# A change to a kernel

A Trainium2 kernel in raw Bass. Each change is traced through the code before it is run; then its result is given, and at the end why.

## The inputs

From the reference program:

~~~python
kernel_name = 'mk_sandwich_d1_jaxref_r8_baf5f8'
~~~

The reference program's inputs, by name, type and shape:

~~~text
L0_attn_x: float32 [4, 1024, 128]
L0_attn_w_qkv: float32 [384, 128]
L0_attn_w_out: float32 [128, 128]
L0_attn_sorf_signs: float32 [16, 4, 3, 64]
L0_attn_sorf_scales: float32 [16, 4, 64]
L0_ffn_gate_w: float32 [8, 128]
L0_ffn_gate_b: float32 [8]
L0_ffn_w1: float32 [8, 128, 512]
L0_ffn_b1: float32 [8, 512]
L0_ffn_w2: float32 [8, 512, 128]
L0_ffn_b2: float32 [8, 128]
~~~

## The kernel

This version passes the check below. Parts that the changes do not touch are left out, as marked.

~~~python
from contextlib import ExitStack
import numpy as np
import concourse.bass as bass
from concourse import mybir
F32 = mybir.dt.float32
F16 = mybir.dt.float16
I32 = mybir.dt.int32
U32 = mybir.dt.uint32
ALU = mybir.AluOpType
ACT = mybir.ActivationFunctionType
AX = mybir.AxisListType
P = 128
NC, L, E = 4, 1024, 128
NT = L // P
CH = 4
NH, D, M = 16, 8, 32
HG = P // M
NG = NH // HG
# ... lines 19 to 22 left out
SLOTS = 4
NX, HID = 8, 512
# ... lines 25 to 40 stand in the diff
POOL_SPLITS = (
    (((SUB, 0),), ((LOW, 0),), ((SUB, 1),), ((LOW, 1),), ((LOW, 2), (SUB, 2)), ((LOW, 3), (LOW, 4))),
# ... lines 43 to 45 left out
GROUPS = (0, 2 * NT), (2 * NT, NT), (3 * NT, NT)
def bc(ap, axis, n):
    shape = list(ap.shape)
    shape.insert(axis, n)
    return ap.unsqueeze(axis).to_broadcast(shape)
def sandwich_kernel(nc, x, wqk, wv, wo, sgn1, sgn2, sgn3, scl, gate_w, gate_b, w1, b1, w2, b2,
                    had, hadp, hmask, smask, cost, sint, out):
# ... lines 53 to 59 stand in the diff
            return ctx.enter_context(nc.sbuf_tensor(name, shape, dt))
        def sem(name):
            return ctx.enter_context(nc.semaphore(name))
        bank = [ctx.enter_context(nc.psum_tensor(f"bank{i}", [P, 512], F32)) for i in range(8)]
        T_BANK, V_BANK, Z_BANK, S_BANK = bank[0], bank[1], bank[2], bank[3]
        QK_BANK, PHI_BANK = bank[4:6], bank[6:8]
        RT_BANK = V_BANK, QK_BANK[0], V_BANK, QK_BANK[1]
        LAST_BANK = PHI_BANK[0]
# ... lines 68 to 71 left out
        ident = sb("ident", [P, P])
# ... lines 73 to 82 left out
        s1_sb, s2_sb, s3_sb = sb("s1_sb", [SP_, P]), sb("s2_sb", [SP_, NH]), sb("s3_sb", [SP_, NH])
        hm_sb = sb("hm_sb", [P, HG])
        early = qphi[:, :, :].rearrange("p g l -> p (g l)")
        scl_sb = early[:, 0:NH * M]
        u3 = early[0:SP_, 512:1024].rearrange("p (g s h x) -> p g s h x", g=NG, s=SLOTS, h=2)
        u1, u2 = early[0:SP_, 1024:1024 + P], early[0:SP_, 1024 + P:1024 + 2 * P]
        t3 = early[:, 1024 + 2 * P:1024 + 3 * P].rearrange("p (g m) -> p g m", g=NG)
        bst, mv = sb("bst", [P, 2, CH, 6]), sb("mv", [P, 2, CH, 2])
# ... lines 91 to 97 stand in the diff
        sq = sb("sq", [P, 2, 512])
        nrm = sb("nrm", [P, NT, 2, NH])
        ek = sb("ek", [P, NT, NH])
# ... lines 101 to 107 stand in the diff
        attT = sb("attT", [P, 2, 512])
        zst, zmv = sb("zst", [P, 2, CH, 6]), sb("zmv", [P, 2, CH, 2])
# ... lines 110 to 112 left out
        xn2 = sb("xn2", [P, RING, RW])
        x2T = sb("x2T", [P, 2, 512])
        w1h, w1l = sb("w1h", [P, NX, HID], F16), sb("w1l", [P, NX, HID], F16)
        w2s = sb("w2s", [P, NX, HC, 2, E], F16)
        stage = xn2[:, 3 * NT:4 * NT, :].rearrange("p t w -> p (t w)")[:, 0:2 * HID].rearrange("p (a f) -> p a f", a=2)
# ... lines 118 to 120 left out
        b2_sb, b2_all = sb("b2_sb", [64, P]), sb("b2_all", [P, P], F16)
        b2_h = sb("b2_h", [64, P], F16)
        sel2 = sb("sel2", [P, NX], F16)
# ... lines 124 to 128 left out
        slot_u = sb("slot_u", [P, 2, TT], U32)
        tokens = lambda a: a.rearrange("p (t e) -> p t e", e=NX)
# ... lines 131 to 137 stand in the diff
        ones8, seg8, placed = (sb(n, [P, NX]) for n in ("ones8", "seg8", "placed"))
# ... lines 139 to 153 stand in the diff
        gew = wide[:, 512:512 + (NB - NA) * NX]
        taken = [0]
        def carve(a, b, dt=F32):
            words = a * b * (1 if dt == F32 else 2) // (1 if dt == F32 else 4)
# ... lines 158 to 172 stand in the diff
        zm, zb = sb("zm", [P, 2, CH]), sb("zb", [P, 2, CH])
        s = {k: sem(k) for k in (
            "route_const", "tail_words", "gates_sub", "gates_exp", "gates_ready", "masks", "ranked", "slots_ready", "bias_ready", "table", "pads_ready", "pads_set", "pads_land",
            "idx_ready", *(f"d_land{c}" for c in range(NC)), "xg_done", "xh_ready", "xg_copied", "h_done", "hi_ready", "lo_ready", "yp_ready",
            "y_done", "y_ready", "f_var", "f_rstd", "f_norm",
            "o_ready", *(f"{k}_land{i}" for k in "gs" for i in range(UN)),
# ... lines 179 to 188 left out
        S = type("Sems", (), s)
        block = ctx.enter_context(nc.Block())
        def expert_words(engine, n, expert_of):
            if n % UN == 0:
                engine.wait_ge(S.table, 1 if n < NA else 2)
# ... lines 194 to 199 left out
        def _(sp):
# ... lines 201 to 203 left out
            for dst, src in ((had_sb[:, :], had), (hadp_sb[:, :], hadp), (s2_sb[:, :], sgn2),
                             (s3_sb[:, :], sgn3), (s1_sb[:, :], sgn1.to_broadcast([SP_, P])),
                             (hm_sb[:, :], hmask), (scl_sb[:, :], scl.to_broadcast([P, NH * M]))):
                sp.dma_start(dst, src).then_inc(S.ld_set, 16)
# ... lines 208 to 210 left out
            for dst, src in ((wo_sb[:, :], wo), (sm_sb[:, :], smask), (gw_sb[:, :], gate_w),
                             (gw_row[:, :], gate_w[E - 1:E, :].to_broadcast([P, NX]))):
                sp.dma_start(dst, src).then_inc(S.ld_gate, 16)
# ... lines 214 to 216 left out
            for x in range(NX):
# ... lines 218 to 220 left out
                sp.dma_start(w_row, w1[x:x + 1, E - 1:E, :].rearrange("x p f -> (x p) f").to_broadcast([P, HID]))\
# ... lines 222 to 228 left out
                    sp.dma_start(gw_sb[E - 1:E, :], gate_b).then_inc(S.ld_gb, 16)
                sp.wait_ge(S.w_sub, x + 1)
# ... lines 231 to 260 stand in the diff
                        .then_inc(S.y_ld1 if q else S.y_ld0, 16)
            load(0, 0)
            load(1, 1)
            with sp.Fori(1, CHUNKS // 2) as pair:
                for q in range(2):
                    sp.wait_ge(S.y_ld1 if q else S.y_ld0, 32 * pair)
                    load(2 * pair + q, q)
            with sp.Fori(0, CHUNKS) as k:
                sp.wait_ge(S.o_ready, k + 1)
                sp.dma_start(out_d[:, bass.ds(CH * k, CH), :], y2[:, bass.ds(CH * k, CH), :]).then_inc(S.o_st, 16)
            sp.wait_ge(S.o_st, 16 * CHUNKS)
        @block.gpsimd
        def _(pool):
            own = [0]
            def settle(ins):
                ins.then_inc(S.pool_own, 1)
                own[0] += 1
                pool.wait_ge(S.pool_own, own[0])
            settle(pool.memset(ident[:, :], 0.0))
            settle(pool.affine_select(out=ident[:, :], in_=ident[:, :], compare_op=ALU.not_equal, fill=1.0,
                                      base=0, pattern=[[-1, P]], channel_multiplier=1))
            settle(pool.memset(mhalf[:, :], -0.5))
            pool.memset(s_sb[:, :], 0.0)
            pool.tensor_copy(ident16[:, :], ident[:, :]).then_inc(S.pool_const, 1)
            pool.memset(rot4[:, :, :, :, SLOTS - 1, :].rearrange("p t a g x -> p (t a g) x"), 0.0)\
                .then_inc(S.slot_zero, 1)
            def route_constants():
# ... lines 288 to 291 left out
                pool.affine_select(out=tri16[:, :], in_=tri16[:, :], compare_op=ALU.is_gt, fill=0.0,
                                   base=0, pattern=[[1, P]], channel_multiplier=-1)
                for at, n in ((0, 2 * NT), (2 * NT * NX, NT)):
                    pool.affine_select(out=fresh[:, at:at + n * NX], in_=fresh[:, at:at + n * NX],
                                       compare_op=ALU.not_equal, fill=0.0, base=0, pattern=[[0, NX], [1, n]],
                                       channel_multiplier=0)
                for half in range(2):
                    settle(pool.affine_select(out=sel2[:, :], in_=sel2[:, :], compare_op=ALU.not_equal,
                                              fill=1.0, base=-32 * half, channel_multiplier=1,
                                              pattern=[[-1, NX]]))
                for t, pattern, b, m in (
                        (tie, [[-1, NX]], NX, 0), (seg8, [[CAP, NX]], 0, 0), (placed, [[CAP, NX]], 0, 0),
# ... lines 304 to 312 stand in the diff
                pool.memset(xn2[:, at:at + last - first, E - 1:E].rearrange("p t o -> p (t o)"), 1.0)
                pool.iota(xn2[:, at:at + last - first, E:E + 1].rearrange("p t o -> p (t o)"),
# ... lines 315 to 323 stand in the diff
                    out=seg_d, out_offset=bass.IndirectOffsetOnAxis(ap=slot_u[:, k, t:t + 1], axis=0),
                    in_=xn2[:, t % RING, :], in_offset=None).then_inc(s[f"d_land{t // NT}"], 16)
# ... lines 326 to 329 left out
            def dispatch_some(n):
                for _ in range(n):
                    if waiting:
                        g, t, k = waiting.pop(0)
                        if t == GROUPS[g][0] and k == 0:
                            pool.wait_ge(S.slots_ready, g + 1)
# ... lines 336 to 339 left out
            def power(src, dst, h, have, value, done):
                pool.wait_ge(have, value)
                pool.tensor_tensor(dst[:, h, :], src[:, h, :], mhalf[:, :], ALU.pow).then_inc(done, 1)
            def add_rotated(c, p):
# ... lines 344 to 346 left out
                for h in range(2):
                    src = slice(h * E // 2, h * E // 2 + E // 2)
                    ins = pool.tensor_tensor(
# ... lines 350 to 355 left out
            def rot_low(c, p):
                pool.wait_ge(S.rh_ready, 4 * c + p + 1)
                parts = rot4[:, 2 * p:2 * p + 2, :, :, :, :].rearrange("p t a g s x -> p (t a g) s x")
                pool.tensor_tensor(parts[:, :, 1, :], rot[:, p % 2, :].rearrange("p (b x) -> p b x", x=2 * GH),
                                   parts[:, :, 0, :], ALU.subtract).then_inc(S.rl_ready, 1)
            def subtract_row(x):
                pool.wait_ge(S.ld_w0, 32 * x + 32)
                pool.tensor_tensor(stage[:, 0, :], stage[:, 0, :], w_row, ALU.subtract).then_inc(S.w_sub, 1)
            def split_low(j):
                x, second = j // 2, j % 2
                pool.wait_ge(S.h_split, j + 1)
                if second:
                    pool.tensor_tensor(w2s[:, x, :, 1, :], stage[:, 1, :].rearrange("p (c o) -> p c o", c=HC),
                                       w2s[:, x, :, 0, :], ALU.subtract).then_inc(S.l_split, 1)
# ... lines 370 to 372 left out
            def scale_v(c, h):
# ... lines 374 to 376 left out
                pool.tensor_tensor(
# ... lines 378 to 380 left out
                    ALU.mult).then_inc(S.vext_ready, 1)
            def step(c, prev, cur, nxt):
# ... lines 383 to 444 left out
                power(yvp, yr, h, S.y_var, 2 * NC - 1 + h, S.y_rstd)
# ... lines 446 to 460 stand in the diff
                pool.wait_ge(S.f_rstd, k + 1)
                pool.tensor_tensor(zb[:, q, :], zm[:, q, :], zr[:, q, :], ALU.mult).then_inc(S.f_bias, 1)
            def add_x2(k):
                pool.wait_ge(S.f_norm, k + 1)
                ts = bass.ds(CH * k, CH)
                pool.tensor_tensor(y2[:, ts, :], x2_sb[:, ts, :], y1[:, ts, :], ALU.add).then_inc(S.o_ready, 1)
            power_f(0, 0)
            power_f(1, 1)
            with pool.Fori(0, CHUNKS // 2 - 1) as pair:
# ... lines 470 to 475 left out
        def _(act):
            def split_high(j):
# ... lines 478 to 482 left out
                else:
                    act.activation(w1h[:, x, :], stage[:, 0, :], ACT.Copy).then_inc(S.h_split, 1)
            def copy(src, dst, have, value, done):
                act.wait_ge(have, value)
                act.activation(dst, src, ACT.Copy).then_inc(done, 1)
            def features_k(c, t):
                act.wait_ge(S.pk_done, NT * c + t + 1)
                act.activation(kphi[:, t, :], PHI_BANK[t % 2][:, :], ACT.Exp).then_inc(S.ek_done, 1)
# ... lines 491 to 508 left out
            def factors(c, h):
# ... lines 510 to 514 left out
                act.activation(ek[:, ts, :], nrm[:, ts, 1, :], ACT.Exp, scale=-0.5).then_inc(S.e_ready, 1)
# ... lines 516 to 527 left out
            def step(c, prev, cur, nxt):
# ... lines 529 to 601 left out
            step(-1, False, False, True)
            step(0, False, True, True)
            for c in range(1, NC - 1):
                step(c, True, True, True)
            step(NC - 1, True, True, False)
            step(NC, True, False, False)
            gate_exponents(2)
# ... lines 609 to 626 stand in the diff
                act.wait_ge(S.f_bias, k + 1)
                for t in range(CH):
                    at = bass.ds(CH * k + t, 1)
                    ins = act.activation(tile(y1, at), tile(y2, at), ACT.Identity, scale=zr[:, q, t:t + 1],
                                         bias=zb[:, q, t:t + 1])
                ins.then_inc(S.f_norm, 1)
            with act.Fori(0, CHUNKS // 2) as pair:
                for q in range(2):
                    normalise(2 * pair + q, q)
        @block.tensor
        def _(pe):
# ... lines 638 to 660 left out
            def rot_transposes(c, p, q):
                dst = RT_BANK[p][:, :].bitcast(F16)
                for g in range(NG):
                    for t in range(2):
                        at = 2 * P * g + P * t
# ... lines 666 to 674 left out
            def sums(c, t):
# ... lines 676 to 682 left out
                for g in range(NG):
                    ins = pe.matmul(S_BANK[:, W * g:W * g + W], kphi[:, t, P * g:P * g + P],
                                    vext[:, t, W * g:W * g + W], start=(t == 0 and g == 0), stop=(t == NT - 1),
                                    skip_group_check=True)
# ... lines 687 to 741 left out
            def rank(g):
                n, dst = GROUPS[g][1] * NX, RANK_BANK[g]
# ... lines 744 to 747 left out
                if g == 1:
                    pe.wait_ge(S.slots_ready, 1)
                pe.matmul(dst[:, 0:n], tri16[:, :], mask16[:, 0:n], start=True, stop=True,
                          skip_group_check=True)
                pe.matmul(dst[:, n:2 * n], ones16[:, :], mask16[:, 0:n], start=True, stop=True,
                          skip_group_check=True).then_inc(S.ranked, 1)
            def step(c, prev, cur, nxt):
# ... lines 755 to 853 left out
            step(-1, False, False, True)
            pe.wait_ge(S.sorf_ready, 1)
            step(0, False, True, True)
            for c in range(1, NC - 1):
                step(c, True, True, True)
            step(NC - 1, True, True, False)
            step(NC, True, False, False)
# ... lines 861 to 890 stand in the diff
            for n in range(NB + 2):
# ... lines 892 to 897 stand in the diff
                    second_layer(n - 2, expert_of[n - 2])
        @block.vector
        def _(dve):
            done = [0]
            base = [0]
# ... lines 903 to 905 left out
            def settle():
                dve.wait_ge(S.dve_done, base[0] + done[0])
            def statistics(tiles, st, m, v, h, ready, minus_mean=None):
# ... lines 909 to 920 left out
                dve.tensor_scalar(v[:, h, :], m[:, h, :, 1], LN_EPS, None, ALU.add).then_inc(ready, 1)
# ... lines 922 to 929 left out
            def rope(c, p):
# ... lines 931 to 939 left out
                for h in range(2):
                    dst, src = (b.rearrange("p (t a h f) -> p t a h f", t=2, a=2, h=2)[:, :, :, k]
                                for b, k in ((rs_[:, p % 2, :], h), (qk[:, :], 1 - h)))
                    ins = dve.tensor_tensor(dst, src, bc(sin_sb[:, 2 * p:2 * p + 2, h, :], 2, 2), ALU.mult)
                ins.then_inc(S.rope_read, 1)
            def squares(c, p):
                dve.wait_ge(S.sq_done, 4 * c + p + 1)
                dve.tensor_reduce(
                    nrm[:, 2 * p:2 * p + 2, :, :].rearrange("p t a (g h) -> p (t a g) h", g=NG),
                    sq[:, p % 2, :].rearrange("p (b s h i) -> p b h s i", s=2, h=HG, i=HALF),
                    AX.XY, ALU.add).then_inc(S.nrm_ready, 1)
            def mask_sums(c):
                dve.wait_ge(S.s_done, c + 1)
                dve.tensor_tensor(s_sb[:, :].rearrange("p (g w) -> p g w", g=NG)[:, :, 0:W],
                                  S_BANK[:, 0:NG * W].rearrange("p (g w) -> p g w", g=NG),
                                  bc(sm_sb[:, :], 1, NG), ALU.mult).then_inc(S.s_ready, 1)
            def divide(c, n):
# ... lines 957 to 970 left out
                dve.tensor_tensor(
                    att[:, 2 * n:2 * n + 2, :].rearrange("p t (h d) -> p (t h) d", d=D),
                    nu.rearrange("p t h d -> p (t h) d")[:, :, 0:D],
                    bc(d3.rearrange("p t h -> p (t h)"), 2, D), ALU.mult).then_inc(S.nu_read, 1)
# ... lines 975 to 977 left out
            def z_normalise(c, h, src=Z_BANK):
                dve.wait_ge(S.z_rstd, 2 * c + h + 1)
                for t, x2 in enumerate(x2_tiles(c, h)):
                    ins = dve.scalar_tensor_tensor(out=x2, in0=src[:, E * t:E * t + E], scalar=zr[:, h, t:t + 1],
# ... lines 982 to 999 left out
            def link(ins):
                mark(ins)
                settle()
# ... lines 1003 to 1009 left out
            def pick(g):
# ... lines 1011 to 1023 left out
                dve.tensor_tensor(mask16[:, 0:f], one1, one2, ALU.add).then_inc(S.masks, 1)
# ... lines 1025 to 1037 left out
            def place(g):
# ... lines 1039 to 1053 left out
                dve.tensor_copy(slot_u[:, :, ts], slots[:, :, 0:n]).then_inc(S.slots_ready, 1)
            def words(start, end):
                of_round = [ebp[:, UN * start + k:UN * end:UN] for k in range(UN)]
                word = of_round[UN - 1]
                for k in range(UN - 2, -1, -1):
                    dst = words_f[:, k % 2, start:end]
                    link(dve.scalar_tensor_tensor(out=dst, in0=word, scalar=float(NX), in1=of_round[k],
                                                  op0=ALU.mult, op1=ALU.add))
                    word = dst
                dve.tensor_copy(words_i[:, start:end], word).then_inc(S.table, 1)
            def by_block(a, n):
                return a[:, 0:n * NX].rearrange("p (b e) -> p b e", e=NX)
# ... lines 1066 to 1081 stand in the diff
                words(0, NA // UN)
            def late_blocks():
# ... lines 1084 to 1091 stand in the diff
                                              op0=ALU.max, op1=ALU.min))
# ... lines 1093 to 1117 stand in the diff
                dve.tensor_copy(b2_all[0:32, :], b2_sb[0:32, :])
                ins = dve.tensor_tensor(b2_all[32:64, :], b2_sb[32:64, :], b2_h[32:64, :], ALU.subtract)
                ins.then_inc(S.bias_ready, 1)
            def step(c, prev, cur, nxt):
                if prev and not nxt:
                    pick(0)
                if prev:
                    z_statistics(c - 1, 0)
                if prev and not nxt:
# ... lines 1127 to 1152 left out
                if prev:
# ... lines 1154 to 1158 left out
                if prev:
                    read_logits(c - 1, 0)
                    y_normalise(c - 1, 1)
# ... lines 1162 to 1169 stand in the diff
                if nxt:
# ... lines 1171 to 1175 left out
                if prev:
# ... lines 1177 to 1190 left out
            for a in range(2):
                ins = dve.tensor_tensor(by_head(u2[:, :])[:, a], by_head(u1[:, :])[:, a],
# ... lines 1193 to 1199 left out
            for a in range(2):
                for slot in range(SLOTS):
                    ins = dve.tensor_tensor(
# ... lines 1203 to 1221 left out
            flat = sorf[:, :, :].rearrange("p g f -> p (g f)")
# ... lines 1223 to 1228 left out
            dve.tensor_tensor(gw_sb[:, :], gw_sb[:, :], gw_row[:, :], ALU.subtract).then_inc(S.gw_ready, 1)
# ... lines 1230 to 1233 left out
            dve.tensor_scalar(wo_sb[:, :], wo_sb[:, :], wo_mean[:, 0:1], None, ALU.add).then_inc(S.wo_ready, 1)
# ... lines 1235 to 1239 left out
            halves = (0, Z_BANK), (1, LAST_BANK)
            for h, src in halves:
                z_statistics(NC - 1, h, src)
            pick(1)
            for h, src in halves:
# ... lines 1245 to 1247 left out
            for h, _ in halves:
                y_statistics(NC - 1, h)
# ... lines 1250 to 1255 stand in the diff
            place(2)
            set_gates(2)
# ... lines 1258 to 1300 stand in the diff
                dve.wait_ge(S.y_ld1 if q else S.y_ld0, 16 * (k - q) + 32)
                ts = slice(CH * k, CH * k + CH)
                ins = dve.tensor_tensor(y2[:, ts, :], y2[:, ts, :], y1[:, ts, :], ALU.add)
                mark(ins)
                settle()
                if k >= 2:
                    dve.wait_ge(S.f_bias, k - 1)
                statistics([tile(y2, slice(CH * k + t, CH * k + t + 1)) for t in range(CH)], zst, zmv, zvp, q,
# ... lines 1309 to 1314 left out
def _constants():
# ... lines 1316 to 1318 left out
    rows = np.arange(P)
# ... lines 1320 to 1354 left out
~~~

## The check

Each version is built for the chip and then run in the instruction-level simulator with its race detector on. The run must end, and the outputs must be finite and agree with the reference within bounds. A version can fail by a data race, a semaphore race, a deadlock, NaN or inf, wrong values, a read of memory that it has not written, or a refusal by the build. The simulator fills memory that was never written with NaN and refuses most reads of bytes that still belong to an earlier tile.

## Change 1, to the kernel above

~~~diff
--- before.py
+++ after.py
@@ -25,16 +25,19 @@
 HC = HID // P
 N = NC * L
 TT = N // P
-NB = (2 * N + NX * (P - 1)) // P
+BR = 2 * P
+NB = (2 * N + NX * (BR - 1)) // BR
+NJ = 2 * NB
 LN_EPS = 1e-5
 DEN_EPS = 1e-6
 CHUNKS = TT // CH
 UN = 8
-NA = 24
-UX = 24
+NA = 16
+UX = 16
 UY = 32
 RW = E + 4
-CAP = N + P
+CAP = N + BR
+SHIFT = 8
 RING = 4 * NT
 ROUNDS = -(-NB // UN)
 SUB, LOW = 0, 1
@@ -53,7 +56,7 @@
     x_d = x.rearrange("(t p) e -> p t e", p=P)
     out_d = out.rearrange("(t p) e -> p t e", p=P)
     seg_d = nc.dram_tensor("segments", (NX * CAP, RW), F32, kind="Internal").ap()
-    y_d = nc.dram_tensor("y_rows", (2 * N + NX * P + UN * P, E), F32, kind="Internal").ap()
+    y_d = nc.dram_tensor("y_rows", (2 * N + NX * BR + UN * P, E), F32, kind="Internal").ap()
     y_v = y_d[0:2 * N, :].rearrange("(t p k) e -> p t k e", p=P, k=2)
     with ExitStack() as ctx:
         def sb(name, shape, dt=F32):
@@ -91,7 +94,8 @@
         vpe, rstd = sb("vpe", [P, 2, CH]), sb("rstd", [P, 2, CH])
         xn = sb("xn", [P, NT, E])
         xT = sb("xT", [P, L])
-        rope_sb = sb("rope_sb", [P, 4, 512])
+        rope_all = sb("rope_all", [P, 2 * NX * RW])
+        rope_sb = rope_all[:, 0:2048].rearrange("p (a f) -> p a f", a=4)
         rc, rs_ = rope_sb[:, 0:2, :], rope_sb[:, 2:4, :]
         rot = sb("rot", [P, 2, 512])
         rot4 = sb("rot4", [P, NT, 2, NG, SLOTS, 2 * GH], F16)
@@ -101,7 +105,8 @@
         v_sb = sb("v_sb", [P, NT, E])
         vext = sb("vext", [P, NT, NG * W])
         qT, kT = sb("qT", [P, NG, L], F16), sb("kT", [P, NG, L], F16)
-        kphi = sb("kphi", [P, NT, NH * M])
+        kphi_all = sb("kphi_all", [P, UX * 2 * RW])
+        kphi = kphi_all[:, 0:NT * NH * M].rearrange("p (t f) -> p t f", t=NT)
         s_sb = sb("s_sb", [P, NG * (NG + 1) * W])
         den = sb("den", [P, 2, 4, 2, NH])
         att = sb("att", [P, NT, E])
@@ -131,7 +136,7 @@
         experts = lambda a: a.rearrange("p (e t) -> p e t", e=NX)
         red = sb("red", [P, 3, TT])
         expo = sb("expo", [P, 2 * NT * (NX + 1)])
-        step_g, gate_blk = sb("step_g", [P, UN]), sb("gate_blk", [P, NB])
+        step_g, gate_blk = sb("step_g", [P, 2 * UN]), sb("gate_blk", [P, NJ])
         mask16 = sb("mask16", [P, 2 * NT * NX], F16)
         tri16, ones16 = sb("tri16", [P, P], F16), sb("ones16", [P, P], F16)
         tie, fresh = sb("tie", [P, NX]), sb("fresh", [P, 3 * NT * NX])
@@ -139,15 +144,16 @@
         count, full, used, need, ends, first, weight, diff = (
             sb(n, [P, NX]) for n in ("count", "full", "used", "need", "ends", "first", "weight", "diff"))
         pad_i = sb("pad_i", [P, NX], I32)
-        pads = rope_sb[:, :, :].rearrange("p a f -> p (a f)")[:, 0:NX * RW].rearrange("p (x w) -> p x w", w=RW)
+        pads = rope_all[:, :].rearrange("p (x h w) -> p x h w", h=2, w=RW)
         count_i = sb("count_i", [P, NX], I32)
         used128 = sb("used128", [P, 1])
-        iota_b, spare = sb("iota_b", [P, NB]), sb("spare", [P, NB])
+        iota_b, spare = sb("iota_b", [P, NB]), sb("spare", [P, NJ])
         eblk, rowf = (xT[:, P * i:P * i + NB] for i in range(2))
         tieblk = sb("tieblk", [P, NB])
         row_i = sb("row_i", [P, NB], I32)
-        other, dest = sb("other", [P, UN]), sb("dest", [P, UN])
-        sca_u = sb("sca_u", [P, NB], U32)
+        other, dest = sb("other", [P, 2 * UN]), sb("dest", [P, 2 * UN])
+        past = sb("past", [P, NB])
+        sca_u = sb("sca_u", [P, NJ], U32)
         ebp = sb("ebp", [1, UN * ROUNDS])
         words_f, words_i = sb("words_f", [1, 2, ROUNDS]), sb("words_i", [1, ROUNDS], I32)
         ge = wide[:, 0:(NB - NA) * NX]
@@ -158,15 +164,15 @@
             flat = qphi[:, :, :].rearrange("p g l -> p (g l)")[:, taken[0]:taken[0] + words]
             taken[0] += words
             return (flat if dt == F32 else flat.bitcast(dt)).rearrange("p (a b) -> p a b", a=a)
-        xgT = carve(2, 2 * E, F16)
-        hid_h, hid_l = carve(2, HID, F16), carve(2, HID, F16)
-        y_part = carve(2, E)
-        rows = kphi[:, :, :].rearrange("p t f -> p (t f)")
-        xg = rows[:, 0:UX * RW].rearrange("p (i w) -> p i w", w=RW)
+        xgT = carve(2, 2 * BR, F16)
+        hid_h, hid_l = carve(2, 2 * HID, F16), carve(2, 2 * HID, F16)
+        y_part = carve(4, E)
+        rows = kphi_all[:, 0:NT * NH * M]
+        xg = kphi_all[:, :].rearrange("p (i h w) -> p i h w", h=2, w=RW)
         y_sb = rot4[:, :, :, :, :, :].rearrange("p t a g s x -> p (t a g s x)").bitcast(F32)\
             .rearrange("p (i e) -> p i e", e=E)
-        XG_BANK, H_BANK, Y_BANK = bank[0:2], bank[4:6], bank[6:8]
-        RANK_BANK = bank[4], bank[4], bank[3]
+        XG_BANK, H_BANK, Y_BANK = bank[0:2], (bank[2:4], bank[4:6]), bank[6:8]
+        RANK_BANK = bank[4], bank[4], bank[5]
         y1 = rows.rearrange("p (t e) -> p t e", e=E)
         y2 = w2s[:, :, :, :, :].rearrange("p x c h e -> p (x c h e)").bitcast(F32)\
             .rearrange("p (t e) -> p t e", e=E)
@@ -231,30 +237,31 @@
                 sp.dma_start(stage[E - 1:E, 0, :], b1[x:x + 1, :]).then_inc(S.ld_b1, 16)
             sp.wait_ge(S.nu_done, 4 * NC)
             for n in range(NB):
-                if n == 0 or n == NA:
-                    sp.wait_ge(S.table, 2 if n else 1)
-                    for c in ((2, 3) if n else (0, 1)):
-                        sp.wait_ge(s[f"d_land{c}"], 16 * 2 * NT)
-                    if n:
-                        sp.wait_ge(S.pads_land, 16 * NX)
-                if n == NA - UN:
+                if n == NA:
                     sp.wait_ge(S.pads_ready, 1)
                     sp.wait_ge(S.pads_set, 1)
                     for x in range(NX):
                         _, (row,) = nc.values_load_multi_w_load_instructions(
-                            pad_i[0:1, x:x + 1], engines=(sp.engine,), min_val=0, max_val=NX * CAP - P)
-                        sp.dma_start(seg_d[bass.ds(row, P), :], pads[:, x, :]).then_inc(S.pads_land, 16)
+                            pad_i[0:1, x:x + 1], engines=(sp.engine,), min_val=0, max_val=NX * CAP - BR)
+                        sp.dma_start(seg_d[bass.ds(row, BR), :].rearrange("(h p) w -> p h w", p=P), pads[:, x, :, :])\
+                           .then_inc(S.pads_land, 16)
+                if n == 0 or n == NA:
+                    sp.wait_ge(S.table, 2 if n else 1)
+                    for c in ((3,) if n else (0, 1, 2)):
+                        sp.wait_ge(s[f"d_land{c}"], 16 * 2 * NT)
+                    if n:
+                        sp.wait_ge(S.pads_land, 16 * NX)
                 if n >= UX:
                     sp.wait_ge(S.xg_done, n - UX + 1)
                     sp.wait_ge(S.idx_ready, (n - UX) // UN + 1)
                 if n >= UN:
                     sp.wait_ge(s[f"g_land{n % UN}"], 16 * (n // UN))
                 _, (row,) = nc.values_load_multi_w_load_instructions(
-                    row_i[0:1, n:n + 1], engines=(sp.engine,), min_val=0, max_val=NX * CAP - P)
-                sp.dma_start(xg[:, n % UX, :], seg_d[bass.ds(row, P), :])\
+                    row_i[0:1, n:n + 1], engines=(sp.engine,), min_val=0, max_val=NX * CAP - BR)
+                sp.dma_start(xg[:, n % UX, :, :], seg_d[bass.ds(row, BR), :].rearrange("(h p) w -> p h w", p=P))\
                     .then_inc(s[f"g_land{n % UN}"], 16)
             for i in range(UN):
-                sp.wait_ge(s[f"s_land{i}"], 16 * ((NB - i + UN - 1) // UN))
+                sp.wait_ge(s[f"s_land{i}"], 16 * ((NJ - i + UN - 1) // UN))
             def load(k, q):
                 for half, dst in enumerate((y1, y2)):
                     sp.dma_start(dst[:, bass.ds(CH * k, CH), :], y_v[:, bass.ds(CH * k, CH), half, :])\
@@ -304,9 +311,9 @@
                         (iota_b, [[1, NB]], 0, 0)):
                     ins = pool.iota(t[:, :], pattern, base=b, channel_multiplier=m,
                                     allow_small_or_imprecise_dtypes=True)
-                for at in range(0, NB, UN):
-                    n = min(UN, NB - at)
-                    ins = pool.iota(spare[:, at:at + n], [[P, n]], base=2 * N + NX * P, channel_multiplier=1,
+                for at in range(0, NJ, UN):
+                    n = min(UN, NJ - at)
+                    ins = pool.iota(spare[:, at:at + n], [[P, n]], base=2 * N + NX * BR, channel_multiplier=1,
                                     allow_small_or_imprecise_dtypes=True)
                 ins.then_inc(S.route_const, 1)
             def token_words(first, last, at):
@@ -315,9 +322,10 @@
                           [[2 * P, last - first]], base=2 * P * first,
                           channel_multiplier=2, allow_small_or_imprecise_dtypes=True).then_inc(S.tail_words, 1)
             def pad_rows():
-                settle(pool.memset(pads[:, :, :], 0.0))
-                pool.memset(pads[:, :, E + 1:RW], float(2 * NX))
-                pool.iota(pads[:, :, E:E + 1].rearrange("p x o -> p (x o)"), [[P, NX]], base=2 * N - 1,
+                settle(pool.memset(pads[:, :, :, :], 0.0))
+                flat = pads.rearrange("p x h w -> p (x h) w")
+                pool.memset(flat[:, :, E + 1:RW], float(2 * NX))
+                pool.iota(flat[:, :, E:E + 1].rearrange("p x o -> p (x o)"), [[P, 2 * NX]], base=2 * N - 1,
                           channel_multiplier=1, allow_small_or_imprecise_dtypes=True).then_inc(S.pads_set, 1)
             def dispatch(t, k):
                 pool.indirect_dma_start(
@@ -446,15 +454,15 @@
             dispatch_some(len(waiting))
             waiting += group(1) + group(2)
             dispatch_some(len(waiting))
-            for n in range(NB):
-                if n % UN == 0:
-                    pool.wait_ge(S.idx_ready, n // UN + 1)
-                pool.wait_ge(S.y_ready, n + 1)
-                if n >= UN:
-                    pool.wait_ge(s[f"s_land{n % UN}"], 16 * (n // UN))
+            for j in range(NJ):
+                if j % (2 * UN) == 0:
+                    pool.wait_ge(S.idx_ready, j // (2 * UN) + 1)
+                pool.wait_ge(S.y_ready, j + 1)
+                if j >= UN:
+                    pool.wait_ge(s[f"s_land{j % UN}"], 16 * (j // UN))
                 pool.indirect_dma_start(
-                    out=y_d, out_offset=bass.IndirectOffsetOnAxis(ap=sca_u[:, n:n + 1], axis=0),
-                    in_=y_sb[:, n % UY, :], in_offset=None).then_inc(s[f"s_land{n % UN}"], 16)
+                    out=y_d, out_offset=bass.IndirectOffsetOnAxis(ap=sca_u[:, j:j + 1], axis=0),
+                    in_=y_sb[:, j % UY, :], in_offset=None).then_inc(s[f"s_land{j % UN}"], 16)
             def power_f(k, q):
                 pool.wait_ge(S.f_var, k + 1)
                 pool.tensor_tensor(zr[:, q, :], zvp[:, q, :], mhalf[:, :], ALU.pow).then_inc(S.f_rstd, 1)
@@ -609,18 +617,22 @@
             def block_step(n):
                 if n < NB:
                     act.wait_ge(S.xg_done, n + 1)
-                    act.activation(xgT[:, n % 2, 0:E], XG_BANK[n % 2][:, 0:E], ACT.Copy).then_inc(S.xh_ready, 1)
+                    act.activation(xgT[:, n % 2, 0:BR], XG_BANK[n % 2][:, 0:BR], ACT.Copy).then_inc(S.xh_ready, 1)
                 if 1 <= n <= NB:
-                    act.wait_ge(S.h_done, n)
-                    act.activation(hid_h[:, (n - 1) % 2, :], H_BANK[(n - 1) % 2][:, :], ACT.Relu)\
-                        .then_inc(S.hi_ready, 1)
+                    q = (n - 1) % 2
+                    for k in range(2):
+                        act.wait_ge(S.h_done, 2 * n - 1 + k)
+                        act.activation(hid_h[:, q, HID * k:HID * k + HID], H_BANK[q][k][:, :], ACT.Relu)\
+                            .then_inc(S.hi_ready, 1)
                 if n >= 2:
-                    act.wait_ge(S.y_done, n - 1)
                     b = n - 2
+                    act.wait_ge(S.y_done, b + 1)
                     if b % UN == 0:
                         act.wait_ge(S.idx_ready, b // UN + 1)
-                    act.activation(y_part[:, n % 2, :], Y_BANK[n % 2][:, E:2 * E], ACT.Copy,
-                                   scale=gate_blk[:, b:b + 1]).then_inc(S.yp_ready, 1)
+                    for k in range(2):
+                        j = 2 * b + k
+                        act.activation(y_part[:, j % 4, :], Y_BANK[b % 2][:, BR * k + E:BR * k + 2 * E], ACT.Copy,
+                                       scale=gate_blk[:, j:j + 1]).then_inc(S.yp_ready, 1)
             for n in range(NB + 2):
                 block_step(n)
             def normalise(k, q):
@@ -861,30 +873,39 @@
             rank(2)
             def row_transposes(b):
                 pe.wait_ge(s[f"g_land{b % UN}"], 16 * (b // UN + 1))
-                pe.transpose(XG_BANK[b % 2][:, 0:E], xg[:, b % UX, 0:E], ident[:, :]).then_inc(S.xg_done, 1)
+                for k in range(2):
+                    ins = pe.transpose(XG_BANK[b % 2][:, P * k:P * k + P], xg[:, b % UX, k, 0:E], ident[:, :])
+                ins.then_inc(S.xg_done, 1)
             def first_layer(b, e):
                 q = b % 2
                 pe.wait_ge(S.xg_copied, b + 1)
                 for c in range(HC):
-                    dst = H_BANK[q][:, P * c:P * c + P]
+                    dst = H_BANK[q][c // 2][:, BR * (c % 2):BR * (c % 2) + BR]
                     high = w1h[:, bass.ds(e, 1), P * c:P * c + P].rearrange("p o f -> p (o f)")
                     low = w1l[:, bass.ds(e, 1), P * c:P * c + P].rearrange("p o f -> p (o f)")
-                    pe.matmul(dst, high, xgT[:, q, 0:E], start=True, stop=False, skip_group_check=True)
-                    pe.matmul(dst, high, xgT[:, q, E:2 * E], start=False, stop=False, skip_group_check=True)
-                    ins = pe.matmul(dst, low, xgT[:, q, 0:E], start=False, stop=True, skip_group_check=True)
-                ins.then_inc(S.h_done, 1)
+                    pe.matmul(dst, high, xgT[:, q, 0:BR], start=True, stop=False, skip_group_check=True)
+                    pe.matmul(dst, high, xgT[:, q, BR:2 * BR], start=False, stop=False, skip_group_check=True)
+                    ins = pe.matmul(dst, low, xgT[:, q, 0:BR], start=False, stop=True, skip_group_check=True)
+                    if c % 2:
+                        ins.then_inc(S.h_done, 1)
             def second_layer(b, e):
                 q = b % 2
-                pe.wait_ge(S.lo_ready, b + 1)
                 for c in range(HC):
+                    if c % 2 == 0:
+                        pe.wait_ge(S.lo_ready, 2 * b + c // 2 + 1)
                     both = w2s[:, bass.ds(e, 1), c, :, :].rearrange("p o h f -> p (o h f)")
                     high = w2s[:, bass.ds(e, 1), c, 0, :].rearrange("p o f -> p (o f)")
-                    pe.matmul(Y_BANK[q][:, 0:2 * E], hid_h[:, q, P * c:P * c + P], both,
-                              start=(c == 0), stop=False, skip_group_check=True)
-                    pe.matmul(Y_BANK[q][:, 0:E], hid_l[:, q, P * c:P * c + P], high, start=False, stop=False,
-                              skip_group_check=True)
-                pe.matmul(Y_BANK[q][:, 0:E], sel2[:, bass.ds(e, 1)].to_broadcast([P, P]), b2_all[:, :],
-                          start=False, stop=True, skip_group_check=True).then_inc(S.y_done, 1)
+                    for k in range(2):
+                        at = BR * c + P * k
+                        pe.matmul(Y_BANK[q][:, BR * k:BR * k + 2 * E], hid_h[:, q, at:at + P], both,
+                                  start=(c == 0 and k == 0), stop=False, skip_group_check=True)
+                        pe.matmul(Y_BANK[q][:, BR * k:BR * k + E], hid_l[:, q, at:at + P], high, start=False,
+                                  stop=False, skip_group_check=True)
+                chosen_bias = sel2[:, bass.ds(e, 1)].to_broadcast([P, P])
+                for k in range(2):
+                    ins = pe.matmul(Y_BANK[q][:, BR * k:BR * k + E], chosen_bias, b2_all[:, :],
+                                    start=False, stop=True, skip_group_check=True)
+                ins.then_inc(S.y_done, 1)
             pe.wait_ge(S.bias_ready, 1)
             pe.wait_ge(S.l_split, 2 * NX)
             expert_of = {}
@@ -892,6 +913,8 @@
                 if n < NB:
                     row_transposes(n)
                     expert_words(pe, n, expert_of)
+                if n == 2:
+                    pe.wait_ge(S.slots_ready, 3)
                 if 1 <= n <= NB:
                     first_layer(n - 1, expert_of[n - 1])
                 if n >= 2:
@@ -1066,16 +1089,16 @@
             def early_blocks():
                 link(dve.tensor_tensor(count[:, :], placed[:, :], seg8[:, :], ALU.subtract))
                 link(dve.tensor_copy(count_i[:, :], count[:, :]))
-                link(dve.tensor_scalar(count_i[:, :], count_i[:, :], 7, None, ALU.arith_shift_right))
+                link(dve.tensor_scalar(count_i[:, :], count_i[:, :], SHIFT, None, ALU.arith_shift_right))
                 link(dve.tensor_copy(full[:, :], count_i[:, :]))
                 link(dve.tensor_tensor_scan(ends[:, :], ones8[:, :], full[:, :], 0.0, ALU.mult, ALU.add))
                 link(dve.tensor_tensor(first[:, :], ends[:, :], full[:, :], ALU.subtract))
-                link(dve.tensor_scalar(weight[:, 0:NX - 1], full[:, 0:NX - 1], -float(P), float(CAP), ALU.mult, ALU.add))
+                link(dve.tensor_scalar(weight[:, 0:NX - 1], full[:, 0:NX - 1], -float(BR), float(CAP), ALU.mult, ALU.add))
                 link(dve.tensor_tensor(by_block(ge, NA), bc(iota_b[:, 0:NA], 2, NX), bc(ends[:, :], 1, NA), ALU.is_ge))
                 link(dve.tensor_reduce(eblk[:, 0:NA], by_block(ge, NA), AX.X, ALU.add))
                 link(dve.tensor_tensor(by_block(gew, NA), by_block(ge, NA), bc(weight[:, :], 1, NA), ALU.mult))
                 link(dve.tensor_reduce(rowf[:, 0:NA], by_block(gew, NA), AX.X, ALU.add))
-                link(dve.scalar_tensor_tensor(out=row_i[:, 0:NA], in0=iota_b[:, 0:NA], scalar=float(P),
+                link(dve.scalar_tensor_tensor(out=row_i[:, 0:NA], in0=iota_b[:, 0:NA], scalar=float(BR),
                                               in1=rowf[:, 0:NA], op0=ALU.mult, op1=ALU.add))
                 link(dve.tensor_scalar(tieblk[:, 0:NA], eblk[:, 0:NA], -1.0, float(NX), ALU.mult, ALU.add))
                 link(dve.tensor_copy(ebp[:, 0:NA], eblk[0:1, 0:NA]))
@@ -1084,8 +1107,8 @@
                 m, bs = NB - NA, slice(NA, NB)
                 dve.tensor_copy(pad_i[:, :], placed[:, :]).then_inc(S.pads_ready, 1)
                 link(dve.tensor_tensor(count[:, :], placed[:, :], seg8[:, :], ALU.subtract))
-                link(dve.tensor_scalar(count_i[:, :], count[:, :], float(P - 1), None, ALU.add))
-                link(dve.tensor_scalar(count_i[:, :], count_i[:, :], 7, None, ALU.arith_shift_right))
+                link(dve.tensor_scalar(count_i[:, :], count[:, :], float(BR - 1), None, ALU.add))
+                link(dve.tensor_scalar(count_i[:, :], count_i[:, :], SHIFT, None, ALU.arith_shift_right))
                 link(dve.tensor_copy(need[:, :], count_i[:, :]))
                 link(dve.tensor_scalar(used[:, :], first[:, :], -1.0, float(NA), ALU.mult, ALU.add))
                 link(dve.scalar_tensor_tensor(out=used[:, :], in0=used[:, :], scalar=0.0, in1=full[:, :],
@@ -1093,25 +1116,26 @@
                 link(dve.tensor_tensor(need[:, :], need[:, :], used[:, :], ALU.subtract))
                 link(dve.tensor_tensor_scan(ends[:, :], ones8[:, :], need[:, :], 0.0, ALU.mult, ALU.add))
                 lo, hi = slice(0, NX - 1), slice(1, NX)
-                link(dve.tensor_scalar(weight[:, lo], need[:, lo], -float(P), float(CAP), ALU.mult, ALU.add))
+                link(dve.tensor_scalar(weight[:, lo], need[:, lo], -float(BR), float(CAP), ALU.mult, ALU.add))
                 link(dve.tensor_tensor(diff[:, lo], used[:, hi], used[:, lo], ALU.subtract))
-                link(dve.scalar_tensor_tensor(out=weight[:, lo], in0=diff[:, lo], scalar=float(P), in1=weight[:, lo],
+                link(dve.scalar_tensor_tensor(out=weight[:, lo], in0=diff[:, lo], scalar=float(BR), in1=weight[:, lo],
                                               op0=ALU.mult, op1=ALU.add))
-                link(dve.tensor_scalar(used128[:, :], used[:, 0:1], float(P), None, ALU.mult))
+                link(dve.tensor_scalar(used128[:, :], used[:, 0:1], float(BR), None, ALU.mult))
                 link(dve.tensor_tensor(by_block(ge, m), bc(iota_b[:, 0:m], 2, NX), bc(ends[:, :], 1, m), ALU.is_ge))
                 link(dve.tensor_reduce(eblk[:, bs], by_block(ge, m), AX.X, ALU.add))
                 link(dve.tensor_scalar(eblk[:, bs], eblk[:, bs], float(NX - 1), None, ALU.min))
                 link(dve.tensor_tensor(by_block(gew, m), by_block(ge, m), bc(weight[:, :], 1, m), ALU.mult))
                 link(dve.tensor_reduce(rowf[:, bs], by_block(gew, m), AX.X, ALU.add))
-                link(dve.scalar_tensor_tensor(out=rowf[:, bs], in0=iota_b[:, 0:m], scalar=float(P),
+                link(dve.scalar_tensor_tensor(out=rowf[:, bs], in0=iota_b[:, 0:m], scalar=float(BR),
                                               in1=rowf[:, bs], op0=ALU.mult, op1=ALU.add))
                 link(dve.tensor_scalar(rowf[:, bs], rowf[:, bs], used128[:, 0:1], placed[:, NX - 1:NX], ALU.add, ALU.min))
                 link(dve.tensor_copy(row_i[:, bs], rowf[:, bs]))
                 link(dve.tensor_scalar(tieblk[:, bs], eblk[:, bs], -1.0, float(NX), ALU.mult, ALU.add))
                 link(dve.tensor_copy(ebp[:, bs], eblk[0:1, bs]))
                 words(NA // UN, ROUNDS)
-                link(dve.scalar_tensor_tensor(out=spare[:, bs], in0=iota_b[:, 0:m], scalar=ends[:, NX - 1:NX],
-                                              in1=spare[:, bs], op0=ALU.is_ge, op1=ALU.mult))
+                pair = spare[:, 2 * NA:2 * NB].rearrange("p (b h) -> p b h", h=2)
+                link(dve.tensor_scalar(past[:, 0:m], iota_b[:, 0:m], ends[:, NX - 1:NX], None, ALU.is_ge))
+                link(dve.tensor_tensor(pair, pair, bc(past[:, 0:m], 2, 2), ALU.mult))
             def expert_biases():
                 dve.wait_ge(S.ld_b, 32)
                 link(dve.tensor_copy(b2_h[:, :], b2_sb[:, :]))
@@ -1162,8 +1186,6 @@
                 if nxt:
                     squares(c + 1, 1)
                     rope(c + 1, 3)
-                if prev and not nxt:
-                    early_blocks()
                 if cur:
                     divide(c, 0)
                     divide(c, 1)
@@ -1250,6 +1272,7 @@
             for h, _ in halves:
                 y_normalise(NC - 1, h)
             expert_biases()
+            early_blocks()
             for h, _ in halves:
                 read_logits(NC - 1, h)
             pick(2)
@@ -1258,43 +1281,49 @@
             late_blocks()
             def destinations(r):
                 n = min(UN, NB - UN * r)
-                bs, at = slice(UN * r, UN * r + n), UN * r % UX
+                bs, js, at = slice(UN * r, UN * r + n), slice(2 * UN * r, 2 * (UN * r + n)), UN * r % UX
                 for i in range(n):
                     dve.wait_ge(s[f"g_land{i}"], 16 * (r + 1))
-                link(dve.tensor_tensor(other[:, 0:n], xg[:, at:at + n, E + 1:E + 2].rearrange("p b o -> p (b o)"),
-                                       tieblk[:, bs], ALU.not_equal))
-                token, gate0, gate1 = (xg[:, at:at + n, E + w:E + w + 1].rearrange("p b o -> p (b o)") for w in (0, 2, 3))
-                link(dve.tensor_tensor(step_g[:, 0:n], gate1, gate0, ALU.subtract))
-                link(dve.tensor_tensor(step_g[:, 0:n], step_g[:, 0:n], other[:, 0:n], ALU.mult))
-                link(dve.tensor_tensor(gate_blk[:, bs], step_g[:, 0:n], gate0, ALU.add))
+                halves = lambda a: a.rearrange("p (b h) -> p b h", h=2)
+                token, first_e, gate0, gate1 = (
+                    xg[:, at:at + n, :, E + w:E + w + 1].rearrange("p b h o -> p b (h o)") for w in range(4))
+                differs, step = halves(other[:, 0:2 * n]), halves(step_g[:, 0:2 * n])
+                link(dve.tensor_tensor(differs, first_e, bc(tieblk[:, bs], 2, 2), ALU.not_equal))
+                link(dve.tensor_tensor(step, gate1, gate0, ALU.subtract))
+                link(dve.tensor_tensor(step, step, differs, ALU.mult))
+                link(dve.tensor_tensor(halves(gate_blk[:, js]), step, gate0, ALU.add))
                 if UN * r < NA:
-                    dve.tensor_tensor(sca_u[:, bs], other[:, 0:n], token, ALU.add).then_inc(S.idx_ready, 1)
+                    dve.tensor_tensor(halves(sca_u[:, js]), differs, token, ALU.add).then_inc(S.idx_ready, 1)
                     return
-                link(dve.tensor_tensor(dest[:, 0:n], other[:, 0:n], token, ALU.add))
-                dve.tensor_tensor(sca_u[:, bs], dest[:, 0:n], spare[:, bs], ALU.max).then_inc(S.idx_ready, 1)
+                link(dve.tensor_tensor(halves(dest[:, 0:2 * n]), differs, token, ALU.add))
+                dve.tensor_tensor(sca_u[:, js], dest[:, 0:2 * n], spare[:, js], ALU.max).then_inc(S.idx_ready, 1)
             def block_step(n):
                 if n < NB:
                     dve.wait_ge(S.xh_ready, n + 1)
-                    dve.tensor_tensor(xgT[:, n % 2, E:2 * E], XG_BANK[n % 2][:, 0:E], xgT[:, n % 2, 0:E],
+                    dve.tensor_tensor(xgT[:, n % 2, BR:2 * BR], XG_BANK[n % 2][:, 0:BR], xgT[:, n % 2, 0:BR],
                                       ALU.subtract).then_inc(S.xg_copied, 1)
                 if 1 <= n <= NB:
                     q = (n - 1) % 2
-                    dve.wait_ge(S.hi_ready, n)
-                    dve.scalar_tensor_tensor(out=hid_l[:, q, :], in0=H_BANK[q][:, :], scalar=0.0,
-                                             in1=hid_h[:, q, :], op0=ALU.max, op1=ALU.subtract)\
-                        .then_inc(S.lo_ready, 1)
+                    for k in range(2):
+                        at = slice(HID * k, HID * k + HID)
+                        dve.wait_ge(S.hi_ready, 2 * n - 1 + k)
+                        dve.scalar_tensor_tensor(out=hid_l[:, q, at], in0=H_BANK[q][k][:, :], scalar=0.0,
+                                                 in1=hid_h[:, q, at], op0=ALU.max, op1=ALU.subtract)\
+                            .then_inc(S.lo_ready, 1)
                 if n in (1, NA + 1):
                     destinations(n // UN)
-                elif n % UN == UN - 3 and n + 3 < NB and n + 3 != NA:
+                elif n % UN == UN - 1 and n + 1 < NB and n + 1 != NA:
                     destinations(n // UN + 1)
                 if n >= 2:
                     b = n - 2
-                    dve.wait_ge(S.yp_ready, b + 1)
-                    if b >= UY:
-                        dve.wait_ge(s[f"s_land{b % UN}"], 16 * ((b - UY) // UN + 1))
-                    dve.scalar_tensor_tensor(out=y_sb[:, b % UY, :], in0=Y_BANK[b % 2][:, 0:E],
-                                             scalar=gate_blk[:, b:b + 1], in1=y_part[:, b % 2, :],
-                                             op0=ALU.mult, op1=ALU.add).then_inc(S.y_ready, 1)
+                    for k in range(2):
+                        j = 2 * b + k
+                        dve.wait_ge(S.yp_ready, j + 1)
+                        if j >= UY:
+                            dve.wait_ge(s[f"s_land{j % UN}"], 16 * ((j - UY) // UN + 1))
+                        dve.scalar_tensor_tensor(out=y_sb[:, j % UY, :], in0=Y_BANK[b % 2][:, BR * k:BR * k + E],
+                                                 scalar=gate_blk[:, j:j + 1], in1=y_part[:, j % 4, :],
+                                                 op0=ALU.mult, op1=ALU.add).then_inc(S.y_ready, 1)
             for n in range(NB + 2):
                 block_step(n)
             def combine(k, q):
~~~

### Trace

1. Hunks in order.
 - Constants: BR=256, NB=(8192+2040)//256=39, NJ=78, NA=UX=16, CAP=4352, SHIFT=8; ROUNDS=5.
 - `y_d` gains rows. `rope_all` 2112 and `kphi_all` 4224 columns replace `rope_sb` 2048 and `kphi` 4096.
 - Gate, index and spare tables become NJ wide; `past` is new; `pads` and `xg` gain a half axis.
 - Carves double. H_BANK becomes banks (2,3) and (4,5); RANK_BANK[2] becomes bank 5.
 - SP: pads move to n=NA, early gathers wait d_land0..2, DMAs carry 256 rows.
 - Pool: `spare`, `pad_rows`, and a scatter loop over NJ.
 - ACT, PE, DVE: two halves per block; PE gains a `slots_ready` wait at n=2.
 - DVE: block arithmetic in BR; `early_blocks` moves after `expert_biases`; `destinations` is retimed.

2. Space. `rope_all` adds 256 B, `kphi_all` 512 B and `past` 156 B per partition; `iota_b`, `tieblk`, `row_i` and `ebp` each shrink by 128 B. Net growth is a few hundred bytes and the total cannot be formed. Carves: 512+1024+1024+512=3072 words, against 4·1024=4096 in `qphi`. They fit.

3. Are 16 early blocks guaranteed full? With groups 0 and 1 placed, 24 tiles give 6144 entries; eight floors lose at most 2040, so the sum of `full` is at least 4104/256, hence 17. Block b of expert e reads CAP·e+256(b−first). This needs `place(1)` before `early_blocks`; its call is among lines left out. The three lines after `pick(1)` and the d_land2 wait are consistent with it, but do not show it. Late blocks: total ceilings ≤39, so need ≤23=NB−NA.

4. Address bounds. An expert holds at most 4096 rows, so the last pad start is 7·4352+4096=34560=NX·CAP−BR, equal to `max_val`. Pad destinations reach 8191+1920+127+1=10239, and `spare` covers 10240 to 11263; `y_d` has 11264 rows. A past block is clamped to `placed[7]`, and its `spare` value wins the `max`. The `spare` slice 32:78 has 46 columns, which matches 23 pairs.

5. Do pads now collide with rope data? They cover all of `rs_`, where formerly they reached 32 columns into it. The call site of `pad_rows` and the reading lines of `add_rotated` are left out, so this is not settled by print. The old pads already covered both halves of `rc`, including the p=3 half, so the call had to follow the last use of `rc`.

6. First-layer reuse. PE at step n writes XG_BANK[n%2] after `first_layer(n-2)` waited `xg_copied` n−1, which follows both reads. ACT writes xgT[n%2] after `xg_done` n+1, behind that matmul in PE program order, and the Trainium skill (TensorE) states that matmuls start and complete in that order. H_BANK[q] is rewritten after `second_layer(n-3)` waited `lo_ready` 2(n−3)+2.

7. Counts. `h_done` is 2 per block; ACT waits 1,2 for block 0 and 77,78 for block 38. Column 256c+128k matches relu's 512·(c//2)+256·(c%2). Each H bank holds two sequential groups; the c=1 start clears bits only after group c=0 is finished, and the data stays.

8. Y accumulation. Only c=0,k=0 starts. It clears the whole bank's bits, so the k=1 matmul finds clear bits in columns 256:512 and overwrites; later ones add. The PSUM rule for disjoint column groups in one bank supports this.

9. Bank changes. Could H_BANK[1] overwrite rank 2 in bank 5 before `place(2)` reads it? `pe.wait_ge(S.slots_ready, 3)` stands before `first_layer(1)`. Could `first_layer(0)` hit Z in bank 2? It waits `xg_copied` 1, which DVE raises only after `z_normalise`, `place(2)` and `late_blocks`.

10. Rings. `destinations` runs at n=1,7,17,23,31 for r=0,1,2,3,4. At n=7 it needs gathers 8..15, free of `xg_done`. At 17 gather 23 needs `xg_done` 8 and `idx_ready` 1. At 23 gather 31 needs 16 and 2. At 31 gather 38 needs 23 and 3. All are available. ACT needs `idx_ready` 3 at n=18, and DVE gives it at 17. No cycle appears.

11. Scatters. Pool at j waits s_land 16·(j//8), so one scatter per semaphore is in flight. DVE at j=32 waits for scatter 0. SP ends on 10 scatters for i=0..5 and 9 for i=6,7, which sum to 78. `words` packs five rounds of eight base-8 digits, below 2^24.

12. `y_part[j%4]`: ACT waits `y_done` b+1, which follows `lo_ready` of b, issued by DVE after its reads of block b−2. Y_BANK rewriting is held by the same chain.

13. Do ACT and DVE meet in one Y bank? ACT's k=0 copy raises `yp_ready` to 2b+1, then ACT reads columns 384:512 while DVE may read 0:128 of the same bank. Nothing orders these two reads. At n=40 there is no `lo` work first, so at that tail DVE is free to start as ACT's second copy runs. The old version had one ACT copy, finished before DVE read. The Trainium skill (PSUM) says that simultaneous reads by two engines in one bank and quadrant collide on hardware. The columns are disjoint and neither access writes, so this is no ordinary data race; whether the detector counts read against read is not shown.

14. Operands: the half-axis APs keep at most three dimensions after broadcast, `past` uses a pointer scalar in SBUF, and the DMA views are p,h,w with matching 128×2×132 shapes. `past` is written by a linked instruction before it is read.

15. Weighing. Values, rings, semaphores and bounds close. The riskiest access is the paired read of Y_BANK in step 13, open only as read against read; the values it delivers are ordered by `dve.wait_ge(S.yp_ready, j + 1)`. The unseen `place(1)` is a lesser risk. A pass is the more likely forecast, with a PSUM bank conflict as the main alternative.

Verdict before the run: it passes the check (chance of passing: 62 in 100).

### Result

The version failed with a data race.

~~~text
PsumBankConflict: PSUM bank conflict (core 0): DVE READ(bank6) and the earlier Activation READ(bank6) both use PSUM bank 6, partitions 0-31, and nothing orders them: the earlier instruction is Activation instruction #212 and engine DVE is only synchronized with Activation instructions through #211.
Prior Instruction I-2357 : ACT Activation out=[dt.float32@qphi_set+2688:[[4096, 128], [1, 128]]] in=[dt.float32@bank6_set+384:[[512, 128], [1, 128]], 0, dt.float32@gate_blk_set+1:[[78, 128], [1, 1]], 0] func=ActivationFunctionType.Copy  update:S[yp_ready]++1
Current Instruction I-9031 : DVE TensorScalarPtr wait:S[yp_ready]>=1 out=[dt.float32@rot4_set:[[4096, 128], [1, 128]]] in=[dt.float32@bank6_set:[[512, 128], [1, 128]], dt.float32@gate_blk_set:[[78, 128], [1, 1]], dt.float32@qphi_set+2560:[[4096, 128], [1, 128]]] op0=AluOpType.mult reverse0=False op1=AluOpType.add reverse1=False apply_transpose=False is_tensor_scalar_addr=False is_scalar_tensor_tensor=True is_tensor_tensor_scan=False negate_second_output=False  update:S[y_ready]++1
~~~

## Trying a fix

Step 13 found this: block 0's `k=1` ACT copy (Activation #212, `bank6` from column 384) is unordered against DVE's `k=0` read of `bank6`, which waits only `yp_ready>=1`. The first DVE read must wait for both copies, `2 * b + 2`.

~~~diff
--- before.py
+++ after.py
@@ -1319,5 +1319,5 @@
                     for k in range(2):
                         j = 2 * b + k
-                        dve.wait_ge(S.yp_ready, j + 1)
+                        dve.wait_ge(S.yp_ready, 2 * b + 2)
                         if j >= UY:
                             dve.wait_ge(s[f"s_land{j % UN}"], 16 * ((j - UY) // UN + 1))
~~~

Both ACT reads of `Y_BANK[b % 2]` now finish before either DVE read, and ACT's next block uses the other bank. ACT's second copy needs nothing from DVE in this step, so no cycle appears; the last count is 78, equal to NJ. The H banks are split by `k`, and the XG reads are ordered already. What remains is a fault in left-out lines, such as the wider `pads` or space, hidden by this early stop. Chance of passing: 86 in 100.

The patched version passed the check.

The run confirms that waiting for both copies closes the bank 6 conflict, and that nothing else in the version fails the check; it was not run on a chip. The patch cures the fault. It gives up the overlap of DVE's `k=0` read with ACT's `k=1` copy, which is the overlap that was at fault. At `k=1` the wait repeats the value already reached, so it adds no order there.

## Why change 1 failed

The rule that decides the case is that two engines' accesses to one PSUM bank and partition group must be ordered, reads against reads and disjoint columns included. The result itself applies it to two reads.

In the kernel before the change, one ACT copy per block came before `dve.wait_ge(S.yp_ready, b + 1)`, so no ACT read of that bank remained when DVE began.

The Trainium skill (PSUM) states that such reads by ScalarE and VectorE raise `PSUM_COLLISION`, and that the readers mostly get wrong data. A chip would be harmed whenever the two reads overlap in time.

The trace in hindsight. Step 13 found the pair and then excused it: "The columns are disjoint and neither access writes, so this is no ordinary data race". It left open whether read against read counts. The check's list does not name a PSUM bank conflict, but the result reports one as a data race, and the page cited in that step already counts two reads. Step 15 then rested on `dve.wait_ge(S.yp_ready, j + 1)`, which orders the values of half `k` but not ACT's other read of the bank.

Step 13 also singled out the tail n=40, as if the `lo` work shielded other steps. It does not. At n=2 that work waits for `hi_ready` 3 and 4, which ACT raises before either Y copy. The same order holds at later steps, and the message already shows block 0.

The H banks escape the same fault because `H_BANK[q][k]` gives each half its own bank. Step 7 counted those halves without drawing the contrast. The patched version leaves them as they are.

To carry over. When one PSUM evacuation is split into halves that share a bank, check that each access of one engine is ordered, one way or the other, against each access of the other engine to the same bank and partition group. Here that means that DVE's first read waits for ACT's last; disjoint columns and read-only access do not make the pair safe.
